# A change to a kernel

A Trainium2 kernel in raw Bass. Each change is traced through the code before it is run; then its result is given, and at the end why.

## The inputs

From the reference program:

~~~python
kernel_name = 'mk_gnn_resnorm_d1_gnn_r32_455fe7'
~~~

The reference program's inputs, by name, type and shape:

~~~text
x: float32 [3125, 128]
src: int32 [53125]
dst: int32 [53125]
L0_gnn_W1: float32 [128, 256]
L0_gnn_as1: float32 [4, 64]
L0_gnn_ad1: float32 [4, 64]
L0_gnn_b1: float32 [256]
L0_gnn_s1W: float32 [128, 256]
L0_gnn_s1b: float32 [256]
L0_gnn_W2: float32 [256, 256]
L0_gnn_as2: float32 [4, 64]
L0_gnn_ad2: float32 [4, 64]
L0_gnn_b2: float32 [256]
L0_gnn_s2W: float32 [256, 256]
L0_gnn_s2b: float32 [256]
L0_gnn_W3: float32 [256, 768]
L0_gnn_as3: float32 [6, 128]
L0_gnn_ad3: float32 [6, 128]
L0_gnn_b3: float32 [128]
L0_gnn_s3W: float32 [256, 128]
L0_gnn_s3b: float32 [128]
~~~

## The kernel

This version passes the check below. Parts that the changes do not touch are left out, as marked.

~~~python
from contextlib import ExitStack
import math
import numpy as np
import concourse.bass as bass
from concourse import mybir
F32 = mybir.dt.float32
I32 = mybir.dt.int32
ALU = mybir.AluOpType
ACT = mybir.ActivationFunctionType
AX = mybir.AxisListType
P = 128
N = 3125
NB = -(-N // P)
NP = NB * P
E = 53125
# ... lines 16 to 18 left out
W = 32
GT = P // W
BN = W - 1
CUTS = 544
CG = 68
# ... lines 24 to 30 left out
BLKS = -(-N // NODES)
XP = N // BLKS
TB = 20
ETILES = BLKS * TB
PAIRS_B = TB // 2
TILES_END = 10
STEP = 17
RING = 3 * STEP
FRONT = P + P // 2
GRID = -(-(E + P // 2) // P)
PW = 21
EXT = 48
RUN = 2 * EXT + P
MW = 2 * (RUN + 1)
CB = 5
CR = CB * TB
NCH = BLKS // CB
# ... lines 48 to 50 left out
LEAD = 2 * P
TRAIL = 12 * P
PADALL = LEAD + E + TRAIL
# ... lines 54 to 57 left out
LEADW = ZW - 4 * PW
# ... lines 59 to 104 left out
def before(of, B):
    return sum(of(b % BLKS) for b in range(B))
def general_path(nc, mem, ps, sem, entered, x, src, dst, params, out):
# ... lines 108 to 127 left out
    edges = sb("edges", [P, 3 * CUTS])
    idx = edges[:, 0:CUTS].bitcast(I32)
# ... lines 130 to 133 left out
    ident = sb("ident", [P, P])
    iota = sb("iota", [P, W])
    spare = sb("spare", [1, 50], I32)
    ones = sb("ones", [1, P])
# ... lines 138 to 194 left out
    def onehots_of(l, par):
        at = 2 * GT * l.H * W + par * l.CT * W
# ... lines 197 to 200 left out
    def ab(l, par):
        if l.number == 2 and par == 1:
            return edges[:, 0:1536]
        at = 1792 + par * l.Q * P
# ... lines 205 to 269 left out
    def give(eng, *names):
        for name in names:
            eng.sem_inc(sem(name), CREDIT[name])
    def give_dma(eng, at, *names):
        for k, name in enumerate(names):
            eng.dma_start(spare[0:1, at + 8 * k:at + 8 * k + 8],
                          src[0:8].unsqueeze(0)).then_inc(sem(name), CREDIT[name])
    def hold(eng, name):
        eng.sem_inc(sem("held"), 1)
# ... lines 279 to 291 left out
    def pipeline(eng, *stages):
        lags = [lag for lag, _ in stages]
        first, end = -(-max(lags) // 2), (NB + min(lags)) // 2
# ... lines 295 to 312 left out
    ACT_LAG, DVE_LAG = 1, 2
    def due(engine, CT, t):
        return [k for k, at in enumerate(STEP_SLOTS[CT][engine]) if at == t]
    def bases(eng, l, c, lag=0):
# ... lines 317 to 323 left out
    def table0_stored(eng):
        eng.wait_ge(sem("features_out"), 32)
        eng.wait_ge(sem("scores_stored"), 32)
        for par in range(2):
            eng.wait_ge(sem(f"xT_out{par}"), after(f"xT_out{par}", 16 * PAIRS[par]))
    def agg_done(eng, l):
        eng.wait_ge(sem("window"), after("window", 4 * (l.tile0 + l.tiles)))
        eng.wait_ge(sem("merged"), after("merged", l.tile0 + l.tiles))
# ... lines 332 to 354 left out
    def cut_pe(pe):
        pe.wait_ge(sem("cut_first"), 1)
        nc.tensor.matmul(ps[0][:, 0:TILES], lhsT=ones[0:1, :], rhs=firstF, start=True, stop=True).then_inc(sem("cut_spread"), 1)
# ... lines 358 to 360 left out
        for k, (name, rows) in enumerate((("cut_edges", cutD), ("cut_edges", cutS), ("cut_factor", cutF))):
            pe.wait_ge(sem(name), 1)
            for g in range(NG8):
                at = ps[2 + k][:, g * CG:(g + 1) * CG] if g < NG8 - 1 else ps[5 + k][:, 0:CG]
                nc.tensor.transpose(at, rows[:, g, :], ident[0:CG, 0:CG]).then_inc(sem("cut_turned"), 1)
        pe.wait_ge(sem("cut_dst"), 2)
        nc.tensor.matmul(ps[0][:, 0:half], lhsT=ones[0:1, :], rhs=cutE[0:1, 0:half], start=True, stop=True).then_inc(sem("cut_firsts"), 1)
        nc.tensor.matmul(ps[1][:, 0:CG], lhsT=ones[0:1, :], rhs=cutE[0:1, half:CUTS], start=True, stop=True).then_inc(sem("cut_firsts"), 1)
# ... lines 369 to 433 left out
    def general_sync(sp):
# ... lines 435 to 438 left out
        for rows, arr in ((srcR, src), (dstR, dst)):
            whole = 3 * TG * P
            left = E - whole
            sp.dma_start(rows[:, 0:3, :], arr[0:whole].rearrange("(g p e) -> p g e", g=3, p=TG)).then_inc(sem("edges_in"), 16)
            sp.dma_start(rows[0:left // P, 3, :], arr[whole:whole + left // P * P].rearrange("(p e) -> p e", e=P)).then_inc(sem("edges_in"), 16)
            sp.dma_start(rows[left // P:left // P + 1, 3, 0:left % P],
                         arr[whole + left // P * P:E].rearrange("(p e) -> p e", p=1)).then_inc(sem("edges_in"), 16)
        sp.wait_ge(sem("nexts_clear"), 1)
        sp.dma_start(nextI[:, 0:3].unsqueeze(2), dst[P:P + 3 * TG * P].rearrange("(g p e) -> p g e", g=3, p=TG)[:, :, 0:1], allow_slow_non_contiguous=True).then_inc(sem("nexts_in"), 16)
        sp.dma_start(nextI[0:TG - 2, 3:4], dst[P * (3 * TG + 1):P * (TILES - 1)].rearrange("(p e) -> p e", e=P)[:, 0:1], allow_slow_non_contiguous=True).then_inc(sem("nexts_in"), 16)
        sp.dma_start(nextI[TG - 2:TG - 1, 3:4], dst[P * (TILES - 1):P * (TILES - 1) + 1].unsqueeze(0), allow_slow_non_contiguous=True).then_inc(sem("nexts_in"), 16)
# ... lines 450 to 459 left out
        for k, rows in enumerate((srcF, dstF, factR)):
            sp.dma_start(rows_d[:, k * P:(k + 1) * P].rearrange("(g p) e -> p g e", p=TG), rows).then_inc(sem("edges_out"), 16)
# ... lines 462 to 465 left out
        def load_tile_scores(l, c, pair, par):
            first = bases(sp, l, c)
# ... lines 468 to 473 left out
            for t in range(l.CT):
                j = t % GT
                sp.dma_start(bblk[j * W:(j + 1) * W, par, t * l.H:(t + 1) * l.H],
                             dtable[l.number][bass.ds(first[t], W), :]).then_inc(sem(f"bwin{par}"), 16)
            for h in range(l.H):
                sp.dma_start(mask[h * l.CT:(h + 1) * l.CT, par, :],
                             masks_d[bass.ds(c * l.CT, l.CT), :]).then_inc(sem(f"mask{par}"), 16)
            sp.dma_start(joins[0:1, par, 0:l.CT], joins_d[0:1, bass.ds(c * l.CT, l.CT)]).then_inc(sem(f"mask{par}"), 16)
            sp.dma_start(arow[0:1, par, 0:l.H * (l.CT + 1)].rearrange("p (h t) -> p h t", h=l.H)[:, :, 1:l.CT + 1],
                         wide(joins_d[1:2, bass.ds(c * l.CT, l.CT)], 1, [1, l.H, l.CT])).then_inc(sem(f"mask{par}"), 16)
        def load_block(l, k, pair, par):
            sp.wait_ge(sem("skip_done"), after("skip_done", NB * l.number + k + 1 - 2))
            hold(sp, "sp")
            sp.dma_start(xT[:, par, 0:l.D].rearrange("p (d n) -> p d n", n=P),
                         xT_d[l.number].rearrange("(d p) n -> p d n", p=P)[:, :, bass.ds(k * P, P)]).then_inc(sem(f"block_in{par}"), 16)
        def load_residual(k, pair, par):
            sp.wait_ge(sem("features"), after("features", NB * 2 + k + 1 - 2))
            hold(sp, "sp")
            sp.dma_start(x0[:, par, :], table[0][bass.ds(k * P, P), 0:P]).then_inc(sem(f"residual_in{par}"), 16)
        def store_rows(s, k, pair, par):
# ... lines 494 to 496 left out
            sp.dma_start(table[s][bass.ds(k * P, P), :], xo[:, par, 0:l.ROW]).then_inc(sem(f"row_out{par}"), 16)
            sp.dma_start(dtable[s][bass.ds(k * P, P), :], bo[:, par, 0:l.H]).then_inc(sem(f"row_out{par}"), 16)
            sp.dma_start(xT_d[s].rearrange("(d p) n -> p d n", p=P)[:, :, bass.ds(k * P, P)],
                         xoT[:, par, 0:l.D].rearrange("p (d n) -> p d n", n=P)).then_inc(sem(f"row_out{par}"), 16)
        def store_transposed(k, pair, par):
            sp.wait_ge(sem("row_copied"), after("row_copied", k + 1))
            hold(sp, "sp")
            sp.dma_start(xT_d[0][:, bass.ds(k * P, P)], xoT[:, par, 0:P]).then_inc(sem(f"xT_out{par}"), 16)
        def load_input(k, pair, par):
            last = isinstance(k, int) and k == NB - 1
            rows = N - (NB - 1) * P if last else P
# ... lines 508 to 511 left out
            sp.dma_start(xo[0:rows, par, 0:P], x[bass.ds(k * P, rows), :]).then_inc(sem(f"input{par}"), 16)
# ... lines 513 to 520 left out
        def layers(plan):
            for l in plan:
# ... lines 523 to 529 left out
                sp.wait_ge(sem("bases_made"), 1)
# ... lines 531 to 558 left out
    def general_gpsimd(pool):
        entered(pool)
        give_dma(pool, 16, "rows0", "rows1")
        pool.memset(ident[:, :], 0.0).then_inc(sem("ident_zero"), 1)
        pool.wait_ge(sem("ident_zero"), 1)
        pool.affine_select(out=ident[:, :], in_=ident[:, :], compare_op=ALU.not_equal, fill=1.0, base=0,
                           pattern=[[-1, P]], channel_multiplier=1).then_inc(sem("ident"), 1)
# ... lines 566 to 575 left out
        def layers(plan):
            for l in plan:
                s = l.number
                rows = g_rows(l)
# ... lines 580 to 584 left out
                def gather(c, pair, par, more):
                    n = l.chunk0 + c
                    T = l.tile0 + c * l.CT
                    pool.wait_ge(sem(f"rows{par}"), after(f"rows{par}", l.slot0 + 16 * l.CT * pair))
                    hold(pool, "pool")
                    pool.tensor_copy(islot[:, par, 0:l.CT], idx[:, bass.ds(c * l.CT, l.CT)]).then_inc(sem("islot"), 1)
                    pool.wait_ge(sem("islot"), n + 1)
                    for t in range(l.CT):
# ... lines 593 to 597 left out
                        ).then_inc(sem(f"rows{par}"), 16)
# ... lines 599 to 601 left out
    def general_scalar(act):
# ... lines 603 to 621 left out
        def layers(plan):
            for l in plan:
                s = l.number
                HT = l.HT
                act.wait_ge(sem("bases_made"), 1)
# ... lines 627 to 661 left out
                def chunk(c, pair, par, more):
                    first = bases(act, l, c, ACT_LAG)
                    for t in range(l.CT):
                        if not (first_chunk(c) and t < ACT_LAG):
                            before = t < ACT_LAG
# ... lines 667 to 677 left out
                def copy_block(k, pair, par):
                    act.wait_ge(sem("heads_done"), after("heads_done", NB * s + k + 1 - 2))
                    hold(act, "act")
                    nc.scalar.activation(ab(l, par)[:, 0:l.Q * P].rearrange("p (q n) -> p q n", n=P),
                                         sums(l)[:, :, bass.ds(k * P, P)], ACT.Copy).then_inc(sem("sums_copied"), 1)
# ... lines 683 to 695 left out
    def general_tensor(pe):
        entered(pe)
        give(pe, "turned", "turned_used", "summed", "heads_done", "skip_done", "row_scored", "row_turned")
        pe.wait_ge(sem("ident"), 1)
        for k, (name, rows) in enumerate((("dst_float", dstF), ("src_float", srcF), ("factors_made", factR))):
            pe.wait_ge(sem(name), 1)
            for g in range(NG4):
                nc.tensor.transpose(ps[k][:, g * TG:(g + 1) * TG], rows[:, g, :], ident[0:TG, 0:TG]).then_inc(sem("edges_turned"), 1)
        pe.wait_ge(sem("ones"), 1)
        pe.wait_ge(sem("dstE"), 1)
        nc.tensor.matmul(ps[3][:, 0:TILES], lhsT=ones[0:1, :], rhs=dstE[0:1, :], start=True, stop=True).then_inc(sem("firsts"), 1)
        nc.tensor.matmul(ps[6][0:1, 0:TILES], lhsT=ident[:, P - 1:P], rhs=dstE, start=True, stop=True).then_inc(sem("firsts"), 1)
# ... lines 708 to 732 left out
        def layers(plan):
            for l in plan:
                s, H, CT, HT = l.number, l.H, l.CT, l.HT
                rows = g_rows(l)
                def turn(c, par, g):
                    pe.wait_ge(sem("turned_copied"), after("turned_copied", pairs_before(l, c, g)))
                    pe.wait_ge(sem("onehots"), pairs_before(l, c, g) + 1)
                    for k in range(2):
                        nc.tensor.transpose(ps[4][:, k * P:k * P + P], onehots_of(l, par)[:, (g + k) * P:(g + k + 1) * P],
                                            ident[:, :]).then_inc(sem("turned"), 1)
# ... lines 743 to 752 left out
                def score_step(step, c, pair, par):
# ... lines 754 to 760 left out
                    elif step == half + 1:
                        pe.wait_ge(sem("scored"), n + 1)
                        hold(pe, "pe")
                        nc.tensor.transpose(ps[6][0:HT, 0:P], scl[:, 0:HT], ident[:, :]).then_inc(sem("score_turned"), 1)
                    elif step == half + 2:
                        pe.wait_ge(sem("segmax"), n + 1)
                        hold(pe, "pe")
                        nc.tensor.transpose(ps[7][0:1, 0:HT], mseg[0:HT, 0:1], ident[0:HT, 0:HT]).then_inc(sem("ends"), 1)
                        nc.tensor.transpose(ps[7][0:1, 128:128 + HT], mseg[0:HT, P - 1:P], ident[0:HT, 0:HT]).then_inc(sem("ends"), 1)
                    elif step == half + 3:
                        pe.wait_ge(sem("running"), n + 1)
                        nc.tensor.matmul(ps[7][0:HT, 256:257], lhsT=rrow[:, 0:HT], rhs=ones[0:1, 0:1], start=True, stop=True).then_inc(sem("spread"), 1)
                        pe.wait_ge(sem("factor"), n + 1)
                        nc.tensor.matmul(ps[7][:, 384:384 + HT], lhsT=ones[0:1, :], rhs=frow[:, 0:HT], start=True, stop=True).then_inc(sem("spread"), 1)
                    else:
                        pe.wait_ge(sem("wT"), n + 1)
                        hold(pe, "pe")
                        nc.tensor.transpose(ps[6][:, 128:128 + HT], wT[0:HT, :], ident[0:HT, 0:HT]).then_inc(sem("weights_turned"), 1)
# ... lines 779 to 806 left out
                for k in range(NB):
                    last = nc.tensor.transpose(ps[7][:, k * H:(k + 1) * H], dm[0:H, k * P:(k + 1) * P], ident[0:H, 0:H])
# ... lines 809 to 811 left out
                def head_products(k, pair, par):
# ... lines 813 to 815 left out
                    for bank, h0, h1 in halves:
                        for h in range(h0, h1):
                            at = (h - h0) * l.C
                            for d in range(l.ND):
                                last = nc.tensor.matmul(ps[bank + par][:, at:at + l.C],
# ... lines 821 to 837 left out
    def general_vector(v):
# ... lines 839 to 859 left out
        v.memset(ones[:, :], 1.0).then_inc(sem("ones"), 1)
# ... lines 861 to 885 left out
        v.tensor_copy(idx[:, 0:TILES], ps[1][:, 0:TILES]).then_inc(sem("idx_made"), 1)
# ... lines 887 to 889 left out
        v.tensor_copy(baseI[:, DVE_LAG:DVE_LAG + TILES], dstE[0:1, :]).then_inc(sem("bases_made"), 1)
        v.wait_ge(sem("firsts"), 2)
# ... lines 892 to 912 left out
        def layers(plan):
            for l in plan:
                s, H, CT, HT, C1 = l.number, l.H, l.CT, l.HT, l.CT + 1
                rows = g_rows(l)
# ... lines 917 to 925 left out
                v.wait_ge(sem("bases_made"), 1)
                def onehots(c, par, g):
                    v.tensor_tensor(onehots_of(l, par)[:, g * P:(g + 2) * P].rearrange("p (t w) -> p t w", w=W),
                                    wide(iota[:, :], 1, [P, 2 * GT, W]),
                                    wide(dloc[:, bass.ds(c * CT + g * GT, 2 * GT)], 2, [P, 2 * GT, W]),
                                    ALU.is_equal).then_inc(sem("onehots"), 1)
                def score_step(step, c, pair, par):
# ... lines 933 to 937 left out
                    elif step == half:
                        v.wait_ge(sem("turned_used"), after("turned_used", l.group0 + (c + 1) * l.GROUPS))
                        v.wait_ge(sem(f"rows{par}"), after(f"rows{par}", l.slot0 + 16 * CT * (pair + 1)))
                        v.tensor_tensor(by_head(sc[:, 0:HT]), rows[:, par * CT:(par + 1) * CT, l.D:l.ROW].rearrange("p t h -> p h t"),
# ... lines 942 to 967 left out
                    elif step == half + 3:
# ... lines 969 to 975 left out
                        v.tensor_tensor(by_head(fdg[0:H, 0:HT]), by_head(fac[0:H, par, 0:HT]),
                                        wide(ident[0:H, 0:H], 2, [H, H, CT]), ALU.mult).then_inc(sem("own_factor"), 1)
# ... lines 978 to 980 left out
                    else:
                        v.wait_ge(sem("weights_turned"), n + 1)
                        v.tensor_tensor(wE[:, par, 0:HT].rearrange("p (t h) -> p t h", h=H),
                                        ps[6][:, 128:128 + HT].rearrange("p (h t) -> p t h", h=H),
                                        wide(factE[:, bass.ds(c * CT, CT)], 2, [P, CT, H]), ALU.mult).then_inc(sem("weights"), 1)
                def weight(c, pair, par, g):
# ... lines 987 to 991 left out
                    for t in range(GT):
                        w = wE[:, par, (g * GT + t) * H:(g * GT + t + 1) * H]
                        last = v.tensor_tensor(weighted_of(l, g)[:, t * H * W:(t + 1) * H * W].rearrange("p (h w) -> p h w", w=W),
# ... lines 995 to 1000 left out
                def merge(T, t, par, at):
# ... lines 1002 to 1004 left out
                    v.tensor_tensor(tmp[:, t % 2, 0:l.Q].rearrange("p (d h) -> p d h", h=H),
                                    sums(l)[:, :, bass.ds(at, 1)].rearrange("p (d h) o -> p d (h o)", h=H),
# ... lines 1007 to 1009 left out
                    v.tensor_tensor(sums(l)[:, :, bass.ds(at, 1)].rearrange("p q o -> p (q o)"), tmp[:, t % 2, 0:l.Q],
                                    z[:, 0:l.QW].rearrange("p (q w) -> p q w", w=W)[:, :, 0], ALU.add).then_inc(sem("merged"), 1)
                def chunk(c, pair, par, more):
                    first = bases(v, l, c, DVE_LAG)
                    for t in range(CT):
# ... lines 1015 to 1021 left out
                        if not (first_chunk(c) and t < DVE_LAG):
                            merge(l.tile0 + c * CT + t - DVE_LAG, (t - DVE_LAG) % CT, par if t >= DVE_LAG else 1 - par, first[t])
# ... lines 1024 to 1056 left out
                def combine(k, pair, par):
# ... lines 1058 to 1063 left out
                    if s < 2:
                        dep(v.tensor_tensor(t1[:, 0:l.HC].rearrange("p (h c) -> p h c", c=l.C),
                                            ps[par][:, 0:l.HC].rearrange("p (h c) -> p h c", c=l.C),
                                            wide(rden[:, bass.ds(k * H, H)], 2, [P, H, l.C]), ALU.mult))
                        v.wait_ge(sem("skip_done"), after("skip_done", eb + 1))
                        v.tensor_tensor(t, t1[:, 0:l.HC], ps[2 + par][:, 0:l.OUT], ALU.add).then_inc(sem("scaled"), 1)
                    else:
                        for half in range(2):
                            last = v.tensor_tensor(t1[:, half * 384:(half + 1) * 384].rearrange("p (h c) -> p h c", c=l.C),
                                                   ps[2 * half + par][:, 0:384].rearrange("p (h c) -> p h c", c=l.C),
                                                   wide(rden[:, bass.ds(k * H + 3 * half, 3)], 2, [P, 3, l.C]), ALU.mult)
# ... lines 1075 to 1081 left out
                def activate(k, pair, par):
# ... lines 1083 to 1090 left out
                    else:
                        y = sums(l)[:, 0, bass.ds(k * P, P)]
# ... lines 1093 to 1100 left out
                        v.tensor_copy(moments[:, bass.ds(k, 1), :].rearrange("p a b -> p (a b)"), moment).then_inc(sem("features"), 1)
# ... lines 1102 to 1119 left out
def fast_path(nc, mem, flag, ps, sem, lsem, x, src, dst, params, out):
    at = [0]
    def sb(shape, dt=F32):
        size = int(np.prod(shape[1:]))
        a = mem[0:shape[0], at[0]:at[0] + size]
        at[0] += size
        assert at[0] <= MEM, at[0]
# ... lines 1127 to 1134 left out
    dst_p, src_p = dram("dst_p", (PADALL,), I32), dram("src_p", (PADALL,), I32)
    mask_d = dram("mask_d", (ETILES, MW))
    dloc_d = dram("dloc_d", (ETILES, P))
# ... lines 1138 to 1145 left out
    wohb = [sb([P, LEADW + TB * 6 * PW]) for _ in range(2)]
    windows0 = at[0]
    oh = [sb([P, TB, PW]) for _ in range(2)]
    oht = [sb([GR, GB, P]) for _ in range(2)]
    gt = [sb([NODES, TB, PW]) for _ in range(2)]
    dlb = [sb([GR, GB, P]) for _ in range(2)]
    mask = [sb([6 * TB, MW]) for _ in range(2)]
    assert at[0] - windows0 >= BLKS * P
    idx = sb([P, ETILES], I32)
    again, dloc, baseB = sb([P, ETILES]), sb([P, ETILES]), sb([P, ETILES])
    baseI = sb([1, BLKS * PAIRS_B], I32)
    ident, iotaF, neg21, ones = sb([P, P]), sb([P, P]), sb([P, PW]), sb([P, P])
    m6, ncol = sb([P, GT5]), sb([P, 1])
    bd, sc0, scl = sb([GR, GB * GT5 * 6]), sb([P, 6 * TB]), sb([P, 6 * (TB + 2)])
    fsc, mseg, expo, wT = (sb([6 * TB, RUN]) for _ in range(4))
    guarded, share, alpha = (sb([6 * TB, P]) for _ in range(3))
# ... lines 1162 to 1169 left out
    colI, negI = sb([P, P], I32), sb([P, PW], I32)
    sI, sF = sb([CR, CR], I32), sb([CR, CR])
    mlow, cols, colw = sb([P, GT5]), sb([CR, 6]), sb([P, 1])
    padD, padS, lead = sb([P, TRAIL // P], I32), sb([P, TRAIL // P], I32), sb([P, LEAD // P], I32)
    base, base0, dfirst, lowest, flags = sb([CR, NCH]), sb([CR, NCH]), sb([CR, NCH]), sb([CR, NCH]), sb([P, 2])
    late, first, final, outside = sb([CR, 1]), sb([CR, 1]), sb([CR, 1]), sb([CR, 2, NCH])
    baseF, gap, gaps, total = sb([1, ETILES]), sb([1, BLKS * PAIRS_B]), sb([1, 2]), sb([1, 2])
    stage0 = sb([P, 2, 256])
    early = [TB * DENSE[0].ROW]
# ... lines 1179 to 1184 left out
    X = by_chunk(scratch(XP, BLKS * 132), 132)
    XI = mem[0:XP, windows0:windows0 + BLKS * P].rearrange("p (k c) -> p k c", c=P)
    dR = by_chunk(scratch(CR, NCH * RUN).bitcast(I32), RUN)
    dRF = by_chunk(scratch(CR, NCH * RUN), RUN)
    mR = by_chunk(scratch(CR, NCH * MW), MW)
    ne = by_chunk(scratch(CR, NCH * (RUN - 1)), RUN - 1)
    rowI, rowF = scratch(1, 6 * CR + GR).bitcast(I32), scratch(1, 6 * CR + GR)
    sR = by_chunk(wohb[0][0:CR, LEADW:LEADW + 640].bitcast(I32), P)
    sRF, dlR = by_chunk(wohb[0][0:CR, LEADW + 640:LEADW + 1280], P), by_chunk(wohb[0][0:CR, LEADW + 1280:LEADW + 1920], P)
    eqR, fR, dR48 = (by_chunk(wohb[1][0:CR, LEADW + k * 640:LEADW + (k + 1) * 640], P) for k in range(3))
# ... lines 1195 to 1204 stand in the diff
        return DVE_STEPS.index(name) + 1
    def slot(B, t):
        return (STEP * (B % BLKS % 3) + t) % RING
    def rows_of(l, B, t0, t1):
        at = slot(B, t0) * l.ROW
        return ring[:, at:at + (t1 - t0) * l.ROW].rearrange("p (t c) -> p t c", c=l.ROW)
    def sums_of(l, B):
        return sumb[B % 2][:, 0:l.Q * SUMW].rearrange("p (q n) -> p q n", n=SUMW)
    def woh_of(l, B):
        return wohb[B % 2][:, LEADW:LEADW + TB * l.H * PW].rearrange("p (t h w) -> p t h w", h=l.H, w=PW)
# ... lines 1215 to 1219 left out
    def scores_of(l):
        return scl[:, 0:l.H * (TB + 2)]
# ... lines 1222 to 1228 left out
    PAIRS0 = [before(pairs, B) for B in range(TOTAL + 1)]
    GROUPS0 = [before(groups, B) for B in range(TOTAL + 1)]
# ... lines 1231 to 1233 left out
        return ps[ZB[(PAIRS0[B] + p) % 4]]
    def z_free(eng, B, p):
        q = PAIRS0[B] + p - 4
        if q >= 0:
            B0 = max(b for b in range(TOTAL) if PAIRS0[b] <= q)
            p0 = q - PAIRS0[B0]
            if p0:
                eng.wait_ge(lsem("col_added"), added(B0, p0))
            else:
                eng.wait_ge(lsem("evacuated"), q + 1)
# ... lines 1244 to 1267 stand in the diff
            sp.wait_ge(sem("X_copied"), c + 1)
            sp.wait_ge(sem("dve_made"), dve_count(f"x_scored{c}"))
            sp.dma_start(feats[0].rearrange("(p k) c -> p k c", k=BLKS)[:, c * CB:(c + 1) * CB, :],
                         X[:, c * CB:(c + 1) * CB, :]).then_inc(sem("feats0_out"), 16)
        sp.wait_ge(sem("dve_made"), dve_count("mask_rows"))
        sp.dma_start(mask_d.rearrange("(c r) e -> r c e", r=CR), mR).then_inc(sem("prep_rows_out"), 16)
        for l in DENSE[1:]:
            w = params[l.number]
            sp.dma_start(Wt[l.number], w["W"].rearrange("(d p) c -> p d c", p=P)).then_inc(sem(f"score_weights{l.number}"), 16)
            for k, name in enumerate(("as", "ad")):
# ... lines 1278 to 1284 left out
    def fast_sp(sp):
        def load_mask(B):
# ... lines 1287 to 1291 left out
            sp.dma_start(mask[B % 2][0:GT5 * groups(i) * l.H, :], wide(mask_d[i * TB:i * TB + GT5 * groups(i), :], 1, [GT5 * groups(i), l.H, MW])).then_inc(lsem(f"mask{B % 2}"), 16)
        def load_locals(B):
# ... lines 1294 to 1298 left out
            for g in range(GB):
                sp.dma_start(dlb[B % 2][:, g, :], wide(dloc_d[i * TB + GT5 * g:i * TB + GT5 * (g + 1), :], 1, [GT5, PW, P])).then_inc(lsem(f"locals{B % 2}"), 16)
# ... lines 1301 to 1345 left out
    def gather_block(pool, B):
        l, i = placed(B)
        for tile in new_tiles(i):
            t = tile + 1 - STEP * i
            if tile + 1 >= RING:
                left = tile + 1 - RING
                reader = left // STEP
                pool.wait_ge(lsem("summed"), PAIRS0[B - i + reader] + (left - STEP * reader) // 2 + 1)
            pool.indirect_dma_start(out=rows_of(l, B, t, t + 1)[:, 0, :], out_offset=None, in_=feats[l.number],
                                    in_offset=bass.IndirectOffsetOnAxis(ap=idx[:, i * TB + t:i * TB + t + 1], axis=0)
                                    ).then_inc(sem(f"rows{B % 3}"), 16)
    def prepare_pool(pool):
        def const(ap, pattern, base=0, channel_multiplier=0):
            pool.iota(ap, pattern=pattern, base=base, channel_multiplier=channel_multiplier).then_inc(sem("iotas"), 1)
        pool.iota(padD, pattern=[[1, TRAIL // P]], base=4000, channel_multiplier=TRAIL // P).then_inc(sem("pads_made"), 1)
        pool.iota(lead, pattern=[[1, LEAD // P]], base=-1000, channel_multiplier=LEAD // P).then_inc(sem("pads_made"), 1)
        const(rowI[:, 0:5 * CR], [[CB * NODES, NCH], [NODES, CB], [0, TB]])
        const(rowI[:, 5 * CR:6 * CR], [[0, CB], [1, TB]])
        const(rowI[:, 6 * CR:6 * CR + GR], [[0, GT5], [1, PW]])
        const(idI, [[1, P]], channel_multiplier=-1)
        const(sI, [[-2, CR // 2], [0, 2]], channel_multiplier=1)
# ... lines 1367 to 1369 left out
        const(negI, [[-1, PW]])
        pool.wait_ge(sem("dve_made"), dve_count("indices_made"))
        pool.wait_ge(sem("feats0_out"), 16 * NCH)
# ... lines 1373 to 1375 left out
    def fast_pool(pool):
        pool.wait_ge(sem("prep_rows_out"), 32)
        pool.wait_ge(sem("dve_made"), dve_count("tables_made"))
        for B in range(1, TOTAL):
            l, i = placed(B)
            if l.number and i == 0:
                for par, count in enumerate(stored(B - 1)):
                    pool.wait_ge(lsem(f"row_stored{par}"), count)
            gather_block(pool, B)
    def prepare_act(act):
        w = params[0]
        load_fifth(act, 0)
        act.dma_start(Wt[0], w["W"].rearrange("(d p) c -> p d c", p=P)).then_inc(sem("score_weights0"), 16)
# ... lines 1389 to 1394 stand in the diff
            n = min(4, BLKS - 4 * k)
            act.wait_ge(sem("pe_prep"), pe_count(f"x_turned{k}"))
            nc.scalar.activation(xT[:, 0, :].rearrange("f (p k) -> f k p", k=BLKS)[:, 4 * k:4 * k + n, :],
                                 ps[5 + k % 2][:, 0:n * XP].rearrange("f (k p) -> f k p", p=XP), ACT.Copy).then_inc(sem("xT_made"), 1)
            if 2 <= k:
                c = k - 2
                nc.scalar.activation(X[:, c * CB:(c + 1) * CB, 0:P], XI[:, c * CB:(c + 1) * CB, :], ACT.Copy).then_inc(sem("X_copied"), 1)
        act.wait_ge(sem("pe_prep"), pe_count("bases_spread"))
        nc.scalar.activation(baseB, ps[1][:, 0:ETILES], ACT.Copy).then_inc(sem("baseB_made"), 1)
    def fast_act(act):
# ... lines 1405 to 1409 left out
        def evacuate(B, p, bases):
# ... lines 1411 to 1417 left out
            else:
                act.wait_ge(lsem("evacuated"), PAIRS0[B] + p)
                o, i_ = sums_of(l, B)[:, :, bass.ds(bases[p] + 1, PW - 1)], z[:, :, :, 1:PW]
# ... lines 1421 to 1446 left out
        act.wait_ge(sem("dve_made"), dve_count("tables_made"))
# ... lines 1448 to 1477 left out
    def prepare_pe(pe):
        pe.wait_ge(sem("dve_made"), dve_count("rows_cast"))
        for k in range(6):
            nc.tensor.matmul(ps[4][0:CR, k:k + 1], lhsT=rowF[0:1, k * CR:(k + 1) * CR], rhs=ones[0:1, 0:1], start=True, stop=True)
        nc.tensor.matmul(ps[4][0:GR, 8:9], lhsT=rowF[0:1, 6 * CR:6 * CR + GR], rhs=ones[0:1, 0:1], start=True, stop=True).then_inc(sem("pe_prep"), 1)
        def turn_x(k):
            n = min(4, BLKS - 4 * k)
            if k < 2:
                pe.wait_ge(sem("x_in0"), 32)
            else:
                pe.wait_ge(sem("x_in1"), 48)
            if k >= 2:
                pe.wait_ge(sem("xT_made"), k - 1)
            for j in range(n):
                last = nc.tensor.transpose(ps[5 + k % 2][:, j * XP:(j + 1) * XP], XI[:, 4 * k + j, :], ident[0:XP, 0:XP])
            last.then_inc(sem("pe_prep"), 1)
        columns = xT[:, 0, :].rearrange("f (p k) -> f k p", k=BLKS)
        def score_x(c):
            pe.wait_ge(sem("xT_made"), (2, 3, 4, 5, 7)[c])
# ... lines 1497 to 1522 stand in the diff
            if c == 4:
                pe.wait_ge(sem("dve_made"), dve_count("x_scored1"))
# ... lines 1525 to 1533 stand in the diff
        last.then_inc(sem("pe_prep"), 1)
    def fast_pe(pe):
        def spread_windows(B):
            l, i = placed(B)
            pe.wait_ge(lsem("node_windows"), B + 1)
            if l.number and i == 0:
                pe.wait_ge(lsem("row_scores"), 2 * BLKS * l.number)
            for g in range(groups(i)):
                last = nc.tensor.matmul(ps[3][0:GR, g * l.H:(g + 1) * l.H], lhsT=gt[B % 2].rearrange("p t w -> p (t w)")[0:nodes(i), g * GR:(g + 1) * GR],
                                        rhs=dnode[l.number % 2][0:nodes(i), i, 0:l.H], start=True, stop=True)
# ... lines 1544 to 1552 left out
        def turn_scores(B):
# ... lines 1554 to 1556 left out
            nc.tensor.matmul(ps[3][0:HT, 32:32 + EXT], lhsT=s[:, 0:HT], rhs=ident[:, P - EXT:P], start=True, stop=True)
            nc.tensor.transpose(ps[3][0:HT, 32 + EXT:32 + EXT + P], s[:, H:H + HT], ident)
            nc.tensor.matmul(ps[3][0:HT, 32 + EXT + P:32 + RUN], lhsT=s[:, 2 * H:2 * H + HT], rhs=ident[:, 0:EXT],
                             start=True, stop=True).then_inc(lsem("scores_turned"), 1)
        def turn_weights(B):
# ... lines 1562 to 1564 left out
            nc.tensor.transpose(ps[4][:, 128:128 + HT], alpha[0:HT, :], ident[0:HT, 0:HT]).then_inc(lsem("weights_back"), 1)
# ... lines 1566 to 1596 left out
        def turn_row(B):
            l, i = placed(B)
            if l.number < 2:
# ... lines 1600 to 1603 left out
                for d in range(2):
                    last = nc.tensor.transpose(ps[6][:, d * NODES:d * NODES + n], rowb[B % 2][0:n, d * P:(d + 1) * P], ident[0:n, 0:n])
# ... lines 1606 to 1615 left out
        pe.wait_ge(sem("dve_made"), dve_count("tables_made"))
# ... lines 1617 to 1664 left out
    def build_windows(v, B, part):
        i = B % BLKS
        if part == 0:
            v.scalar_tensor_tensor(out=gt[B % 2], in0=wide(baseB[0:NODES, i * TB:(i + 1) * TB], 2, [NODES, TB, PW]), scalar=ncol[0:NODES, :],
                                   in1=wide(neg21[0:NODES, :], 1, [NODES, TB, PW]), op0=ALU.subtract, op1=ALU.is_equal).then_inc(lsem("node_windows"), 1)
        elif part == 1:
            if B >= 2:
                v.wait_ge(lsem("weighted"), GROUPS0[B - 1])
            v.tensor_tensor(oh[B % 2], wide(iotaF[:, 0:PW], 1, [P, TB, PW]), wide(dloc[:, i * TB:(i + 1) * TB], 2, [P, TB, PW]),
                            ALU.is_equal).then_inc(lsem("onehots"), 1)
        else:
            v.wait_ge(lsem(f"locals{B % 2}"), 16 * GB * (B // 2 + 1))
            v.tensor_scalar(oht[B % 2], dlb[B % 2], colw[0:GR, :], None, ALU.is_equal).then_inc(lsem("windows_built"), 1)
    def prepare_dve(v):
        v.memset(padS, 0).then_inc(sem("pads_made"), 1)
        link(v, v.memset(ones, 1.0))
        v.wait_ge(sem("iotas"), 3)
        v.tensor_copy(rowF, rowI).then_inc(sem("dve_made"), 1)
        v.wait_ge(sem("iotas"), 9)
        v.tensor_scalar(ident, idI, 0.0, None, ALU.is_equal)
        v.tensor_scalar(sF, sI, 0.0, None, ALU.is_equal)
        v.tensor_copy(ncol, pI)
        v.tensor_copy(iotaF, colI)
        v.tensor_copy(neg21, negI)
        link(v, v.tensor_scalar(mlow, mI, 0.0, None, ALU.is_ge))
        v.scalar_tensor_tensor(out=m6, in0=mI, scalar=float(PW - 1), in1=mlow, op0=ALU.is_le, op1=ALU.mult)
        v.wait_ge(sem("pe_prep"), pe_count("columns"))
        v.tensor_copy(colw[0:GR, :], ps[4][0:GR, 8:9])
        link(v, v.tensor_copy(cols, ps[4][0:CR, 0:6]))
        v.tensor_scalar(late, cols[:, 5:6], 2.0, None, ALU.is_ge)
        v.tensor_scalar(first, cols[:, 5:6], 0.0, None, ALU.is_equal)
        v.tensor_scalar(final, cols[:, 5:6], float(TB - 1), None, ALU.is_equal)
        v.memset(flags, 0.0)
        v.memset(scl, 0.0)
        v.memset(ring[:, 0:262], 0.0)
        v.memset(wohb[0][:, 0:LEADW], 0.0)
        v.memset(wohb[1][:, 0:LEADW], 0.0)
        v.memset(mR[:, :, 0:1], -BIG)
        v.memset(mR[:, :, RUN:RUN + 1], -BIG)
# ... lines 1704 to 1717 stand in the diff
        v.tensor_scalar(base, base0, late[:, 0:1], None, ALU.mult).then_inc(sem("dve_made"), 1)
        v.wait_ge(sem("dve_made"), dve_count("bases_made"))
        link(v, v.tensor_tensor(lowest, base, cols[:, 0:NCH], ALU.add))
        v.tensor_tensor(dlR, own, wide(lowest, 2, [CR, NCH, P]), ALU.subtract).then_inc(sem("dve_made"), 1)
        link(v, v.tensor_tensor(dR48, own, dRF[:, :, 2 * EXT:2 * EXT + P], ALU.is_equal))
        v.tensor_reduce(flags[0:CR, 0:1], dR48, axis=AX.XY, op=ALU.max)
        v.tensor_tensor(outside[:, 0, :], dRF[:, :, EXT - 1:EXT].rearrange("p c o -> p (c o)"), cols[:, 0:NCH], ALU.is_ge)
        link(v, v.scalar_tensor_tensor(out=outside[:, 1, :], in0=cols[:, 0:NCH], scalar=float(NODES), in1=dRF[:, :, EXT + P:EXT + P + 1].rearrange("p c o -> p (c o)"),
                                       op0=ALU.add, op1=ALU.is_gt))
        v.tensor_scalar(outside[:, 0, :], outside[:, 0, :], first[:, 0:1], None, ALU.mult)
        link(v, v.tensor_scalar(outside[:, 1, :], outside[:, 1, :], final[:, 0:1], None, ALU.mult))
        v.tensor_reduce(flags[0:CR, 1:2], outside, axis=AX.XY, op=ALU.max).then_inc(sem("dve_made"), 1)
        v.wait_ge(sem("pe_prep"), pe_count("base_row"))
        pair_bases = ps[4][0:1, 0:ETILES].rearrange("p (b t) -> p b t", t=2)[:, :, 0]
        v.tensor_copy(baseI, pair_bases)
        v.tensor_copy(baseF, ps[4][0:1, 0:ETILES]).then_inc(sem("dve_made"), 1)
        def x_scored(c):
            v.wait_ge(sem("pe_prep"), pe_count(f"x_scores{c}"))
            v.tensor_copy(X[:, c * CB:(c + 1) * CB, P:P + 4], ps[XBANK[c]][0:XP, 0:4 * CB].rearrange("p (k c) -> p k c", c=4)).then_inc(sem("dve_made"), 1)
        v.wait_ge(sem("dve_made"), dve_count("base_row_kept"))
        nine = baseF.rearrange("p (b t) -> p b t", t=TB)
        gap9 = gap.rearrange("p (b t) -> p b t", t=PAIRS_B)
        end = BLKS - 1
        top = pairs(end) - 1
        v.tensor_tensor(gap9[:, :, 0:PAIRS_B - 1], nine[:, :, 2:TB:2], nine[:, :, 0:TB - 2:2], ALU.subtract)
        link(v, v.tensor_scalar(gap9[:, :, PAIRS_B - 1:PAIRS_B], nine[:, :, TB - 2:TB - 1], -1.0, float(NODES - 1), ALU.mult, ALU.add))
        link(v, v.memset(gap9[:, end:BLKS, top + 1:PAIRS_B], 0.0))
        link(v, v.tensor_scalar(gap9[:, end:BLKS, top:top + 1], nine[:, end:BLKS, 2 * top:2 * top + 1], -1.0, float(nodes(end) - 1), ALU.mult, ALU.add))
        link(v, v.tensor_reduce(gaps[:, 0:1], gap, axis=AX.X, op=ALU.max))
        v.tensor_scalar(gaps[:, 1:2], gaps[:, 0:1], float(PW - 1), None, ALU.is_gt)
        x_scored(0)
        v.wait_ge(sem("pe_prep"), pe_count("flags_summed"))
# ... lines 1750 to 1760 stand in the diff
        link(v, v.tensor_copy(dloc, ps[3][:, 0:ETILES]))
        x_scored(3)
        x_scored(4)
        v.wait_ge(sem("baseB_made"), 1)
        v.wait_ge(sem("pe_prep"), pe_count("node_scores"))
        n = nodes(BLKS - 1)
        v.tensor_copy(dnode[0][:, 0:BLKS - 1, 0:4], ps[7][0:NODES, 128:124 + 4 * BLKS].rearrange("p (b c) -> p b c", c=4))
        v.tensor_copy(dnode[0][0:n, BLKS - 1, 0:4], ps[7][0:n, 124 + 4 * BLKS:128 + 4 * BLKS])
        v.wait_ge(sem("pe_prep"), pe_count("factors_turned"))
        v.tensor_scalar(again, ps[2][:, 0:ETILES], LN2, None, ALU.mult).then_inc(sem("dve_made"), 1)
        v.wait_ge(sem("dve_made"), dve_count("tables_made"))
    def fast_dve(v):
# ... lines 1773 to 1779 left out
        def score(B):
# ... lines 1781 to 1784 left out
            v.wait_ge(sem(f"rows{B % 3}"), rows_landed(B))
            turn = min(T, RING - slot(B, 0))
            for t0, t1 in ((0, turn), (turn, T)):
                if t0 < t1:
                    last = v.tensor_tensor(sc0[:, t0 * l.H:t1 * l.H].rearrange("p (t h) -> p t h", h=l.H), rows_of(l, B, t0, t1)[:, :, l.D:l.ROW],
# ... lines 1790 to 1795 left out
            v.tensor_tensor(scores_of(l)[:, l.H:l.H + HT].rearrange("p (t h) -> p t h", h=l.H), sc0[:, 0:HT].rearrange("p (t h) -> p t h", h=l.H),
                            wide(again[:, i * TB:i * TB + T], 2, [P, T, l.H]), ALU.add).then_inc(lsem("scored"), 1)
        def segment_max(B):
            l, i = placed(B)
            HT = GT5 * groups(i) * l.H
            turned = ps[3][0:HT, 32:32 + RUN]
            v.wait_ge(lsem(f"mask{B % 2}"), 16 * (B // 2 + 1))
            v.wait_ge(lsem("scores_turned"), B + 1)
            v.tensor_tensor_scan(fsc[0:HT, :], mask[B % 2][0:HT, 0:RUN], turned, 0.0, ALU.add, ALU.max).then_inc(lsem("forward"), 1)
            v.wait_ge(lsem("forward"), B + 1)
            v.tensor_tensor_scan(mseg[0:HT, ::-1], mask[B % 2][0:HT, RUN:0:-1], fsc[0:HT, ::-1], 0.0,
# ... lines 1807 to 1809 left out
        def alphas(B):
            l, i = placed(B)
            HT = GT5 * groups(i) * l.H
            own = slice(EXT, EXT + P)
            within = mask[B % 2][0:HT, RUN + 1:MW]
            v.wait_ge(lsem("weights_T"), B + 1)
            v.tensor_tensor_scan(fsc[0:HT, :], within[:, 0:RUN], wT[0:HT, :], 0.0, ALU.mult, ALU.add).then_inc(lsem("summed_forward"), 1)
            v.wait_ge(lsem("summed_forward"), B + 1)
            v.tensor_tensor_scan(mseg[0:HT, RUN - 1:EXT - 1:-1], within[:, RUN:EXT:-1], fsc[0:HT, RUN - 1:EXT - 1:-1], 0.0,
# ... lines 1819 to 1835 left out
        def add_column(B, p, bases):
            l, i = placed(B)
            z = sums_psum(l, bank(B, p))
            c = sums_of(l, B)[:, :, bass.ds(bases[p], 1)].rearrange("p (d h) o -> p d (h o)", h=l.H)
# ... lines 1840 to 1951 left out
    return dve_count("path_known"), {"sync": (prepare_sp, settled_sp, fast_sp), "gpsimd": (prepare_pool, settled_pool, fast_pool), "scalar": (prepare_act, None, fast_act),
            "tensor": (prepare_pe, None, fast_pe), "vector": (prepare_dve, None, fast_dve)}
def build(nc, x, src, dst, params, out):
    ctx = ExitStack()
    with ctx:
        sems = {}
        def sem(name):
            if name not in sems:
                sems[name] = ctx.enter_context(nc.semaphore(name))
            return sems[name]
# ... lines 1962 to 1968 left out
        mem = ctx.enter_context(nc.sbuf_tensor("mem", [P, MEM], F32))
        flag = ctx.enter_context(nc.sbuf_tensor("flag", [1, 1], I32))
        ps = [ctx.enter_context(nc.psum_tensor(f"ps{i}", [P, 512], F32)) for i in range(8)]
        known, fast = fast_path(nc, mem, flag[0:1, 0:1], ps, sem, branch(), x, src, dst, params, out)
        def entered(eng):
            eng.sem_inc(sem("general_entered"), 1)
            eng.wait_ge(sem("general_entered"), 5)
        general = general_path(nc, mem, ps, branch(), entered, x, src, dst, params, out)
        block = ctx.enter_context(nc.Block())
        def run(eng, name):
            prepare, settled, layers = fast[name]
            prepare(eng)
            eng.wait_ge(sem("dve_made"), known)
            _, (irregular,) = nc.values_load_multi_w_load_instructions(
                flag[0:1, 0:1], engines=[eng.engine], min_val=0, max_val=1, skip_runtime_bounds_check_because="the flag is 0 or 1")
            with eng.If(irregular > 0):
                if settled is not None:
                    settled(eng)
                general[name](eng)
            with eng.Else():
                layers(eng)
# ... lines 1990 to 2004 left out
def kernel(**inputs):
# ... lines 2006 to 2013 left out
    x, src, dst = put("x"), put("src"), put("dst")
# ... lines 2015 to 2019 left out
    build(nc, x, src, dst, params, out)
    r = run_bass_kernel_spmd(nc, [arrays], core_ids=[0])
    return r.results[0]["out_0"]
~~~

## The check

Each version is built for the chip and then run in the instruction-level simulator with its race detector on. The run must end, and the outputs must be finite and agree with the reference within bounds. A version can fail by a data race, a semaphore race, a deadlock, NaN or inf, wrong values, a read of memory that it has not written, or a refusal by the build. The simulator fills memory that was never written with NaN and refuses most reads of bytes that still belong to an earlier tile. The race detector takes semaphore waits and drains, with what follows from them, as order. Queue order serves between TensorE's matmuls and transposes, except in the row-tile case below; on another engine it does not order a compute instruction's write after an earlier compute instruction's read, whatever the distance. It also counts as data races, when nothing orders them, two engines on one PSUM bank and 32-partition quadrant, reads included; two matmuls from different row tiles of one tiling mode into one bank and quadrant; and two Pool instructions in which different Q7 cores both read or both write the same 16 partitions, the cores being counted from each operand's start partition. A wait on an engine's compute instruction covers its earlier compute instructions. Most reads of SBUF or PSUM bytes last written under another tensor's name are refused, padding included.

## Change 1, to the kernel above

~~~diff
--- before.py
+++ after.py
@@ -1195,10 +1195,10 @@
     stage = [stage0, sumb[1][:, 0:512].rearrange("p (k c) -> p k c", k=2),
              sumb[0][:, 0:1536].rearrange("p (k c) -> p k c", k=2)]
     prod = sumb[1][:, 512:1280]
-    PE_STEPS = ("columns", "src_turned", "pair_firsts", "base_row", "x_turned0", "x_turned1", "locals_turned", "x_turned2", "bases_spread", "x_scores0",
-                "flags_summed", "x_turned3", "x_scores1", "x_turned4", "x_scores2", "x_turned5", "x_scores3", "x_turned6", "x_scores4", "node_scores", "factors_turned")
-    DVE_STEPS = ("rows_cast", "x_vectors", "src_cast", "firsts", "indices_made", "bases_made", "local_rows", "flags_made", "base_row_kept",
-                 "x_scored0", "path_known", "x_scored1", "mask_rows", "x_scored2", "factor_rows", "x_scored3", "x_scored4", "tables_made")
+    PE_STEPS = ("columns", "x_turned0", "x_turned1", "pair_firsts", "x_turned2", "base_row", "x_scores0", "locals_turned", "flags_summed", "x_turned3",
+                "x_scores1", "x_turned4", "x_scores2", "x_turned5", "src_turned", "x_scores3", "x_turned6", "x_scores4", "node_scores", "bases_spread", "factors_turned")
+    DVE_STEPS = ("rows_cast", "x_vectors", "firsts", "bases_made", "local_rows", "flags_made", "base_row_kept",
+                 "x_scored0", "path_known", "src_cast", "x_scored1", "mask_rows", "x_scored2", "indices_made", "factor_rows", "x_scored3", "x_scored4", "tables_made")
     def pe_count(name):
         return PE_STEPS.index(name) + 1
     def dve_count(name):
@@ -1244,24 +1244,31 @@
     def load_fifth(eng, c):
         eng.dma_start(XI[:, c * CB:(c + 1) * CB, :], x.rearrange("(p k) c -> p k c", k=BLKS)[:, c * CB:(c + 1) * CB, :]
                       ).then_inc(sem("x_in0" if c < 2 else "x_in1"), 16)
-    def load_windows(eng, padded, rows, before, length, name):
+    def load_windows(eng, edges, rows, before, length, first, last, name, pad=0):
         for c in range(NCH):
-            at = STEP * P * CB * c - FRONT + LEAD - before
-            eng.dma_start(rows[:, c, :], bass.AP(padded.tensor, at, [[STEP * P, CB], [P, TB], [1, length]])).then_inc(sem(name), 16)
+            i0, i1 = max(first, CB * c), min(last, CB * (c + 1))
+            if i0 < i1:
+                at = STEP * P * i0 - FRONT - before + pad
+                eng.dma_start(rows[(i0 - CB * c) * TB:(i1 - CB * c) * TB, c, :],
+                              bass.AP(edges.tensor, at, [[STEP * P, i1 - i0], [P, TB], [1, length]])).then_inc(sem(name), 16)
+    def pad_ends(eng, edges, padded, front, trail, name):
+        eng.dma_start(padded[LEAD:LEAD + 20 * P].rearrange("(p e) -> p e", e=20), edges[0:20 * P].rearrange("(p e) -> p e", e=20)).then_inc(sem(name), 16)
+        eng.dma_start(padded[LEAD + 400 * P:LEAD + E].rearrange("(p e) -> p e", e=77), edges[400 * P:E].rearrange("(p e) -> p e", e=77)).then_inc(sem(name), 16)
+        eng.dma_start(padded[LEAD + E:PADALL].rearrange("(p e) -> p e", p=P), trail).then_inc(sem(name), 16)
+        eng.dma_start(padded[0:LEAD].rearrange("(p e) -> p e", p=P), front).then_inc(sem(name), 16)
     def prepare_sp(sp):
-        sp.dma_start(dst_p[LEAD:LEAD + E].rearrange("(p e) -> p e", e=425), dst.rearrange("(p e) -> p e", e=425)).then_inc(sem("dst_padded"), 16)
-        sp.dma_start(src_p[LEAD:LEAD + E].rearrange("(p e) -> p e", e=425), src.rearrange("(p e) -> p e", e=425)).then_inc(sem("src_padded"), 16)
+        load_fifth(sp, 1)
+        load_windows(sp, dst, dR, EXT, RUN, 1, BLKS - 1, "dst_rows")
+        load_fifth(sp, 3)
         sp.wait_ge(sem("pads_made"), 3)
-        sp.dma_start(dst_p[LEAD + E:PADALL].rearrange("(p e) -> p e", p=P), padD).then_inc(sem("dst_padded"), 16)
-        sp.dma_start(dst_p[0:LEAD].rearrange("(p e) -> p e", p=P), lead).then_inc(sem("dst_padded"), 16)
-        sp.dma_start(src_p[LEAD + E:PADALL].rearrange("(p e) -> p e", p=P), padS).then_inc(sem("src_padded"), 16)
-        sp.dma_start(src_p[0:LEAD].rearrange("(p e) -> p e", p=P), padS[:, 0:LEAD // P]).then_inc(sem("src_padded"), 16)
-        load_fifth(sp, 1)
-        load_fifth(sp, 3)
-        sp.wait_ge(sem("dst_padded"), 48)
-        load_windows(sp, dst_p, dR, EXT, RUN, "dst_rows")
-        sp.wait_ge(sem("src_padded"), 48)
-        load_windows(sp, src_p, sR, 0, P, "src_rows")
+        pad_ends(sp, dst, dst_p, lead, padD, "dst_padded")
+        pad_ends(sp, src, src_p, padS[:, 0:LEAD // P], padS, "src_padded")
+        sp.wait_ge(sem("dst_padded"), 64)
+        for i in (0, BLKS - 1):
+            load_windows(sp, dst_p, dR, EXT, RUN, i, i + 1, "dst_rows", LEAD)
+        sp.wait_ge(sem("src_padded"), 64)
+        for i in (0, BLKS - 1):
+            load_windows(sp, src_p, sR, 0, P, i, i + 1, "src_rows", LEAD)
         sp.wait_ge(sem("dve_made"), dve_count("local_rows"))
         sp.dma_start(dloc_d.rearrange("(c r) e -> r c e", r=CR), dlR).then_inc(sem("prep_rows_out"), 16)
         for c in range(NCH):
@@ -1389,6 +1396,7 @@
         for k, name in enumerate(("as", "ad")):
             act.dma_start(stage[0][:, k, :], w[name].rearrange("h c -> (h c)").unsqueeze(0).broadcast_to([P, 256])
                           ).then_inc(sem("score_weights0"), 16)
+        load_windows(act, src, sR, 0, P, 1, BLKS - 1, "src_rows")
         load_fifth(act, 2)
         load_fifth(act, 4)
         for k in range(7):
@@ -1497,26 +1505,21 @@
             for k in range(CB):
                 last = nc.tensor.matmul(ps[XBANK[c]][0:XP, 4 * k:4 * k + 4], lhsT=columns[:, c * CB + k, :], rhs=vv[0][:, 0, 0:4], start=True, stop=True)
             last.then_inc(sem("pe_prep"), 1)
-        pe.wait_ge(sem("dve_made"), dve_count("src_cast"))
-        for c in range(NCH):
-            last = nc.tensor.transpose(ps[2][:, c * CR:(c + 1) * CR], sRF[:, c, :], ident[0:CR, 0:CR])
-        last.then_inc(sem("pe_prep"), 1)
+        turn_x(0)
+        turn_x(1)
         pe.wait_ge(sem("dve_made"), dve_count("firsts"))
         nc.tensor.matmul(ps[4][0:CR, 16:16 + NCH], lhsT=sF, rhs=dfirst, start=True, stop=True).then_inc(sem("pe_prep"), 1)
+        turn_x(2)
         pe.wait_ge(sem("dve_made"), dve_count("bases_made"))
         for c in range(NCH):
             last = nc.tensor.matmul(ps[4][0:1, c * CR:(c + 1) * CR], lhsT=base[:, c:c + 1], rhs=ident[0:CR, 0:CR], start=True, stop=True)
         last.then_inc(sem("pe_prep"), 1)
-        turn_x(0)
-        turn_x(1)
+        score_x(0)
         pe.wait_ge(sem("dve_made"), dve_count("local_rows"))
         for c in range(NCH):
             last = nc.tensor.transpose(ps[3][:, c * CR:(c + 1) * CR], dlR[:, c, :], ident[0:CR, 0:CR])
         last.then_inc(sem("pe_prep"), 1)
-        turn_x(2)
         pe.wait_ge(sem("dve_made"), dve_count("base_row_kept"))
-        nc.tensor.matmul(ps[1][:, 0:ETILES], lhsT=ones[0:1, :], rhs=baseF, start=True, stop=True).then_inc(sem("pe_prep"), 1)
-        score_x(0)
         nc.tensor.matmul(ps[3][0:1, 504:506], lhsT=ones[:, 0:1], rhs=flags, start=True, stop=True).then_inc(sem("pe_prep"), 1)
         turn_x(3)
         for c in range(1, NCH):
@@ -1525,9 +1528,16 @@
             score_x(c)
             if c < 4:
                 turn_x(c + 3)
+            if c == 2:
+                pe.wait_ge(sem("dve_made"), dve_count("src_cast"))
+                for k in range(NCH):
+                    last = nc.tensor.transpose(ps[1][:, k * CR:(k + 1) * CR], sRF[:, k, :], ident[0:CR, 0:CR])
+                last.then_inc(sem("pe_prep"), 1)
         for b in range(BLKS):
             last = nc.tensor.matmul(ps[7][0:nodes(b), 128 + 4 * b:132 + 4 * b], lhsT=xT[:, 0, b * NODES:b * NODES + nodes(b)], rhs=vv[0][:, 0, 4:8], start=True, stop=True)
         last.then_inc(sem("pe_prep"), 1)
+        pe.wait_ge(sem("dve_made"), dve_count("indices_made"))
+        nc.tensor.matmul(ps[1][:, 0:ETILES], lhsT=ones[0:1, :], rhs=baseF, start=True, stop=True).then_inc(sem("pe_prep"), 1)
         pe.wait_ge(sem("dve_made"), dve_count("factor_rows"))
         for c in range(NCH):
             last = nc.tensor.transpose(ps[2][:, c * CR:(c + 1) * CR], fR[:, c, :], ident[0:CR, 0:CR])
@@ -1704,14 +1714,10 @@
         v.memset(mR[:, :, RUN + 1:RUN + 2], 0.0)
         link(v, v.memset(mR[:, :, MW - 1:MW], 0.0))
         score_vectors(v, DENSE[0]).then_inc(sem("dve_made"), 1)
-        v.wait_ge(sem("src_rows"), 16 * NCH)
-        v.tensor_copy(sRF, sR).then_inc(sem("dve_made"), 1)
-        v.wait_ge(sem("dst_rows"), 16 * NCH)
+        v.wait_ge(sem("dst_rows"), 16 * (NCH + 2))
         link(v, v.tensor_copy(dRF, dR))
         own = dRF[:, :, EXT:EXT + P]
         v.tensor_copy(dfirst, dRF[:, :, EXT:EXT + 1].rearrange("p c o -> p (c o)")).then_inc(sem("dve_made"), 1)
-        v.wait_ge(sem("pe_prep"), pe_count("src_turned"))
-        v.tensor_copy(idx, ps[2][:, 0:ETILES]).then_inc(sem("dve_made"), 1)
         v.wait_ge(sem("pe_prep"), pe_count("pair_firsts"))
         link(v, v.tensor_tensor(base0, ps[4][0:CR, 16:16 + NCH], cols[:, 0:NCH], ALU.subtract))
         link(v, v.tensor_scalar(base0, base0, 0.0, float(NODES), ALU.max, ALU.min))
@@ -1750,11 +1756,15 @@
         link(v, v.tensor_reduce(total[:, 0:1], ps[3][0:1, 504:506], axis=AX.X, op=ALU.add))
         link(v, v.tensor_tensor(total[:, 1:2], total[:, 0:1], gaps[:, 1:2], ALU.add))
         v.tensor_scalar(flag, total[:, 1:2], 0.0, None, ALU.is_gt).then_inc(sem("dve_made"), 1)
+        v.wait_ge(sem("src_rows"), 16 * (NCH + 2))
+        v.tensor_copy(sRF, sR).then_inc(sem("dve_made"), 1)
         link(v, v.tensor_tensor(ne, dRF[:, :, 0:RUN - 1], dRF[:, :, 1:RUN], ALU.not_equal))
         x_scored(1)
         v.tensor_scalar(mR[:, :, 1:RUN], ne, -BIG, None, ALU.mult)
         v.tensor_scalar(mR[:, :, RUN + 2:MW - 1], ne, -1.0, 1.0, ALU.mult, ALU.add).then_inc(sem("dve_made"), 1)
         x_scored(2)
+        v.wait_ge(sem("pe_prep"), pe_count("src_turned"))
+        v.tensor_copy(idx, ps[1][:, 0:ETILES]).then_inc(sem("dve_made"), 1)
         link(v, v.tensor_tensor(eqR, sRF, own, ALU.is_equal))
         v.tensor_tensor(fR, eqR, ne[:, :, EXT:EXT + P], ALU.mult).then_inc(sem("dve_made"), 1)
         v.wait_ge(sem("pe_prep"), pe_count("locals_turned"))
~~~

### Trace

1. Hunks, in order.
 - Step lists: `PE_STEPS` and `DVE_STEPS` are reordered, which sets every `pe_count` and `dve_count`.
 - `load_windows`, `pad_ends`, `prepare_sp`: block windows 1 to 23 come straight from `dst`/`src`. Only the ends of `dst_p`/`src_p` are filled. Semaphores `dst_rows`, `src_rows`, `dst_padded`, `src_padded`; buffers `dR`, `sR`.
 - `prepare_act`: gains the `src` middle windows into `sR`.
 - `prepare_pe`: `turn_x(0)`, `turn_x(1)` become the first steps after "columns"; the source transpose moves behind `score_x(2)` and from bank 2 to bank 1; the `bases_spread` matmul moves behind the node scores.
 - `prepare_dve`: the `sRF` cast moves behind the flag, and the `idx` copy behind `x_scored(2)`, reading `ps[1]`.

2. Window arithmetic: N=3125, E=53125 and `CB=5`. The use of `nodes`, `NCH` and `load_fifth` with XP·BLKS = 3125 fits BLKS=25, XP=125, so NCH=5, CR=100, ETILES=500. For `dst`, i0=1 gives at = 2176-192-48 = 1936. Block 23 ends at 50048-240+2432+223 = 52463, below 53125. Chunk 0 fills rows 20:100 from four blocks; chunks 1 to 3 fill 0:100; chunk 4 fills 0:80. End block 0 starts at 256-240 = 16 and fills rows 0:20; block 24 starts at 52224-240+256 = 52240 and ends at 54895, inside PADALL = 256+53125+1536 = 54917. Every row is filled once, in bounds.

3. Do the filled ends of the padded copies cover those reads? Block 0 of `dst` reads elements 16 to 2671; `lead` fills 0:256 and the first copy fills 256:2816. Block 24 reads from 52240; the second copy fills from 256+51200 = 51456 to 53381 (1925 = 25·77 elements), and the trail fills the rest. The source reads 64 to 2623 and from 52288, both covered. Four DMAs of 16 make 64, which is what `wait_ge(sem("dst_padded"), 64)` asks for, and likewise for `src_padded`. No printed line reads the unfilled middle.

4. Row semaphores: five middle DMAs plus two end DMAs give 7·16 = 112 = `16 * (NCH + 2)`. `src_rows` is raised from two queues, but its only printed wait asks for the full total, so no partial sum can meet it. `sR` lies at `LEADW` onward of `wohb[0]`; the memset of `wohb[0][:, 0:LEADW]` does not touch it. The early DMAs into `dR` meet no earlier printed writer.

5. Counts on the PE side. Code order: columns 1, x_turned0 2, x_turned1 3, pair_firsts 4, x_turned2 5, base_row 6, x_scores0 7, locals_turned 8, flags_summed 9, x_turned3 10, x_scores1 11, x_turned4 12, x_scores2 13, x_turned5 14, src_turned 15, x_scores3 16, x_turned6 17, x_scores4 18, node_scores 19, bases_spread 20, factors_turned 21. The list agrees entry by entry.

6. Counts on the vector side. `rowF` 1, score vectors 2, `dfirst` 3, `base` 4, `dlR` 5, flags 6, `baseF` 7, x_scored0 8, `flag` 9, `sRF` 10, x_scored1 11, mask rows 12, x_scored2 13, `idx` 14, `fR` 15, x_scored3 16, x_scored4 17, `again` 18. The list agrees.

7. Does the new order close a waiting cycle? PE stands at `turn_x(2)` for `xT_made` 1, which ScalarE gives after x_turned0. PE waits for `firsts` after x_turned1; the vector engine gives it after "columns" and `dst_rows`. `src_cast` follows `path_known`, which needs flags_summed (9), issued before. `indices_made` needs src_turned (15), issued before `bases_spread`. ScalarE waits for `bases_spread` only after its last x copy, and the vector engine waits for `baseB_made` after x_scored4. No cycle.

8. Bank 1: the source transpose writes `ps[1]`, the vector engine copies it to `idx`, and the `bases_spread` matmul into `ps[1]` waits for `indices_made`. ScalarE reads after `bases_spread`. That chain is ordered. Whether `XBANK` names bank 1 is in left-out lines.

9. Operands of the moved `turn_x(0)`. It issues `nc.tensor.transpose(ps[5 + k % 2]..., XI[:, 4 * k + j, :], ident[0:XP, 0:XP])`. `XI` is covered by `pe.wait_ge(sem("x_in0"), 32)`, the sum of `load_fifth` 0 and 1. Who writes `ident`, and does PE wait for it? The writer is the vector line `v.tensor_scalar(ident, idI, 0.0, None, ALU.is_equal)`. It stands after `v.tensor_copy(rowF, rowI).then_inc(sem("dve_made"), 1)` and after `v.wait_ge(sem("iotas"), 9)`.

10. PE waits before that transpose, from the start of `prepare_pe`: `dve_count("rows_cast")` = 1, then `x_in0` at 32. For k=0 and 1, `if k >= 2` skips the `xT_made` wait. The body of `prepare_pe` up to the diff is printed whole. In the old order the removed `pe.wait_ge(sem("dve_made"), dve_count("src_cast"))` stood ahead of both turns. It was met by a vector instruction issued after the `ident` write, so it covered that write. The new code drops it and puts nothing in its place; the next vector wait, for `firsts`, comes after `turn_x(1)`.

11. Can another path order it? `dve_made` at 1 covers vector instructions up to `rowF` only; `ident` is later. `x_in0` is raised by DMAs whose issuers, `load_fifth(sp, 1)` at the top of `prepare_sp` and `load_fifth(act, 0)` near the top of `prepare_act`, have no printed wait on the vector engine. The vector engine's `columns` wait makes it follow PE, not the reverse. So eight transposes read `ident` with no order against its write. The Trainium skill's overview states that engines run in parallel and synchronise only through semaphores, so neither the length of the x loads nor program text settles it. If the x data came first, the stationary or moving identity would be unwritten NaN; if later, the values would be right, yet the accesses stay unordered.

12. Remaining moved reads. `score_x(0)` reads `vv[0]`, with `bases_made` (4) already waited, covering x_vectors (2). `turn_x(2)` follows `firsts`, so `ident` is ordered there. `sF` and `dfirst` follow `firsts`. `flags` and `baseF` follow `base_row_kept`. `dloc` from `ps[3]` is read after `flags_summed`, the last PE write printed in that bank's preparation. `eqR` reads `sRF` after the cast, with `idx`'s wait between. These close.

13. The forecast is a data race on `ident`: the vector engine's write against the first TensorE transposes of `turn_x(0)` and `turn_x(1)`. It is unordered on every schedule, and a read of memory not yet written would only be its consequence when the x loads win. No other fault found comes earlier.

Verdict before the run: it fails with a data race (chance of passing: 4 in 100).

### Result

The version failed with a data race.

~~~text
RaceCondition: Single-core race (core 0)
READ(mem) without proper synchronization with prior op WRITE(mem) which is DVE instruction #4, but this READ is only synchronized with DVE instructions through #3.
Prior Instruction I-36483 : DVE TensorScalarPtr wait:S[iotas]>=9 out=[dt.float32@mem_set+40174:[[53180, 128], [1, 128]]] in=[dt.int32@mem_set+44825:[[53180, 128], [1, 128]], 0] op0=AluOpType.is_equal reverse0=False op1=AluOpType.bypass reverse1=False apply_transpose=False is_tensor_scalar_addr=False is_scalar_tensor_tensor=False is_tensor_tensor_scan=False negate_second_output=False 
Current Instruction I-26739 :  PE Matmult wait:S[x_in0]>=32 out=[dt.float32@ps5_set:[[512, 128], [1, 125]]] in=[dt.float32@mem_set+40174:[[53180, 125], [1, 125]], dt.float32@mem_set+33296:[[53180, 125], [1, 128]]] start_tensor_calc=True stop_tensor_calc=True is_transpose=True tile_size=(128, 128) tile_position=(0, 0) 
~~~

## Trying a fix

Steps 9 to 11 found it. The message's PE Matmult, waiting only for `x_in0` at 32, reads `ident` at 40174, written by DVE instruction #4; PE is synchronized through #3, the `rows_cast` copy. A `dve_made` wait past that write is needed; `x_vectors`, count 2, is the earliest.

~~~diff
--- before.py
+++ after.py
@@ -1506,4 +1506,5 @@
                 last = nc.tensor.matmul(ps[XBANK[c]][0:XP, 4 * k:4 * k + 4], lhsT=columns[:, c * CB + k, :], rhs=vv[0][:, 0, 0:4], start=True, stop=True)
             last.then_inc(sem("pe_prep"), 1)
+        pe.wait_ge(sem("dve_made"), dve_count("x_vectors"))
         turn_x(0)
         turn_x(1)
~~~

The `x_vectors` increment follows the `ident` write, so both early turns are ordered after it. PE has already issued `columns`, and the old, later `src_cast` wait stood at this same place, so no waiting cycle should arise; no count changes. The remaining risk is a hidden fault: `XBANK` is left out, and `score_x(0)` and the bank 1 transposes moved. The old long hold of bank 1 makes a clash there unlikely. Chance of passing: 86 in 100.

The patched version passed the check.

The run confirms that the wait closes the race and that no second fault appears under this checker; the patched version was not run on a chip. It cures the fault but adds more order than needed: both early turns now also follow the memsets and `score_vectors`, none of whose results they read. Another place to mend is an increment on a vector instruction between the `ident` write and the wait for `columns`, with its own entry in `DVE_STEPS`. The forecast's remark on `XBANK` guesses at left-out lines.

## Why change 1 failed

The deciding rule is the checker's: between two engines, order comes from semaphore waits and drains, with what follows from them. The Trainium skill's page "Trainium Architecture — The Big Picture" gives the matching rule for the chip: engines run in parallel, synchronise only through semaphores, and unsynchronised access to shared memory is a real hazard. A chip could therefore transpose with an unfinished identity (not run).

In the passing kernel the waits for `src_cast`, `firsts` and `bases_made` stood before both turns, and any one of them protected the turns. The change moves the first behind `score_x(2)` and moves the turns ahead of the other two.

The trace in hindsight. Steps 9 to 11 decided it, and they hold: they gave the writer, the uncovered read and the removed wait. Step 8 left `XBANK` open, and step 2 inferred BLKS=25, because `NODES` stands in left-out lines. The patched version keeps the new bank 1 use, the split window loads and the reordered steps unchanged and passes, so under this checker those doubts are settled; the trace named no second fault.

To carry over. When a block is moved ahead of another engine's step, or the block that carried a wait is moved away, list every operand of the moved instructions and of those left behind, and find which remaining wait, or other order, covers each writer. Constants such as an identity may have been ordered only by a wait meant for other data.
